# A change to a kernel

A Trainium2 kernel in raw Bass. Each change is traced through the code before it is run; then its result is given, and at the end why.

## The inputs

From the reference program:

~~~python
kernel_name = 'mk_sandwich_d1_jaxref_r4_2397e0'
~~~

The reference program's inputs, by name, type and shape:

~~~text
L0_attn_h_t: float32 [4, 2048, 512]
L0_attn_Wc: float32 [512, 128]
L0_attn_bc: float32 [128]
L0_attn_Wcq: float32 [128, 512]
L0_attn_bcq: float32 [512]
L0_attn_Wqr: float32 [128, 256]
L0_attn_bqr: float32 [256]
L0_attn_Wckv: float32 [512, 128]
L0_attn_bckv: float32 [128]
L0_attn_Wck: float32 [128, 512]
L0_attn_bck: float32 [512]
L0_attn_Wkr: float32 [512, 256]
L0_attn_bkr: float32 [256]
L0_attn_Wv: float32 [128, 512]
L0_attn_bv: float32 [512]
L0_attn_Wo: float32 [512, 512]
L0_attn_bo: float32 [512]
L0_ffn_gate_w: float32 [64, 512]
L0_ffn_gate_up_proj: float32 [64, 512, 384]
L0_ffn_down_proj: float32 [64, 192, 512]
L0_ffn_shared_gate_w: float32 [384, 512]
L0_ffn_shared_up_w: float32 [384, 512]
L0_ffn_shared_down_w: float32 [512, 384]
~~~

## The kernel

This version passes the check below. Parts that the changes do not touch are left out, as marked.

~~~python
from contextlib import ExitStack
import numpy as np
import concourse.bass as bass
from concourse import mybir
F32 = mybir.dt.float32
F32R = mybir.dt.float32r
BF16 = mybir.dt.bfloat16
I32 = mybir.dt.int32
U32 = mybir.dt.uint32
ALU = mybir.AluOpType
ACT = mybir.ActivationFunctionType
AX = mybir.AxisListType
P = 128
T = 4 * 2048
NT = T // P
D = 512
KD = D // P
H = 16
DH = 32
DR = 16
DQ = DH + DR
HS = 64
DC = 128
SCALE = 1.0 / float(np.sqrt(DQ))
E = 64
TOPK = 6
CAP = 128
I = 192
SI = 384
EPS = 1e-5
B4 = 4
NBLK = P // (2 * B4)
BIG = 1.0e30
PI = I // 2
NW = 4
G = 2
GU = SI + E // 2
C_ID, C_TRI, C_NEG, C_IOTA, C_ROW, C_TILE, C_MISS, C_END = np.cumsum([0, P, P, B4, P, 1, 1, 1]).tolist()
def constants():
    c = np.zeros((P, C_END), np.float32)
    p = np.arange(P)
    c[:, C_ID:C_ID + P] = np.eye(P)
    c[:, C_TRI:C_TRI + P] = p[:, None] <= p[None, :]
    c[:, C_NEG:C_NEG + B4] = np.where((p[:, None] // H) % B4 == np.arange(B4), 0.0, -BIG)
    c[:, C_IOTA:C_IOTA + P] = p[None, :]
    c[:, C_ROW] = p
    c[:, C_TILE] = P * p
    c[:, C_MISS] = P - T - p
    return c
class Count:
    def __init__(self, sem, per, total, n=1, place=0):
        self.sem, self.per, self.total, self.n, self.place = sem, per, total, n, place
    def at(self, t, k=None):
        k = self.per if k is None else k
        if not isinstance(t, int):
            return t * (self.per // self.n) + (k - self.place * self.per // self.n)
        m = (t - self.place) // self.n
        return min(max(m * self.per + k, 0) if m >= 0 else 0, self.total // self.n * self.per)
def settle(eng):
    eng.nop(nofuse=True)
def layer_kernel(nc, x, cst, w_lat, b_lat, w_q, b_q, w_ck, b_ck, w_v, b_v, w_o, b_o,
                 w_gu, w_sd, w_eg, w_ed, out):
    x1_d = nc.dram_tensor("x1_scratch", (T, D), F32).ap()
    xf_d = nc.dram_tensor("xf_scratch", (T + CAP, D + E), F32).ap()
    acc_d = [nc.dram_tensor(f"acc_scratch{n}", (T + CAP, D), F32).ap() for n in range(2)]
    h_d = nc.dram_tensor("h_scratch", (T, SI), F32).ap()
    v_d = nc.dram_tensor("v_scratch", (2, P, D), F32).ap()
    o_d = nc.dram_tensor("o_scratch", (2, P, D), F32).ap()
    rank_d = nc.dram_tensor("rank_scratch", (NT, E, P), BF16).ap()
    with ExitStack() as ctx:
        def sb(name, shape, dt=F32):
            return ctx.enter_context(nc.sbuf_tensor(name, shape, dt))
        with ExitStack() as early:
            wlat, wq, wck, wv = (early.enter_context(nc.sbuf_tensor(name, shape, F32R)) for name, shape in (
# ... lines 75 to 77 left out
        w_in = [Count(ctx.enter_context(nc.semaphore(f"w_in{n}")), 32, E, NW, n) for n in range(NW)]
        w1_d = w_eg.rearrange("e (p c) n -> (e p) (c n)", c=KD)
        w2_d = w_ed.rearrange("e (p c) n -> (e p) (c n)", c=2)
        def load_expert(sp, e, place):
            a, b = ((w1_d[e * P:(e + 1) * P, :], w2_d[e * PI:(e + 1) * PI, :]) if isinstance(e, int) else
                    (w1_d[bass.ts(e, P), :], w2_d[bass.ts(e, PI), :]))
            sp.dma_start(w1[:, place].rearrange("p c n -> p (c n)"), a).then_inc(w_in[place].sem, 16)
            sp.dma_start(w2[0:PI, place].rearrange("p c n -> p (c n)"), b).then_inc(w_in[place].sem, 16)
        c = sb("c", [P, C_END])
        tri = sb("tri", [P, P], BF16)
        all_ranks = sb("all_ranks", [NT, E, P], BF16)
        ranks_in = ctx.enter_context(nc.semaphore("ranks_in"))
# ... lines 90 to 92 left out
def group(ap):
    return ap.rearrange("(g p r) d -> (g p) (r d)", p=P, r=G)
def token_pipeline(nc, x, cst, w_lat, b_lat, w_q, b_q, w_ck, b_ck, w_v, b_v, w_o, b_o, w_gu,
                   x1_d, xf_d, h_d, acc_d, v_d, o_d, rank_d, wlat, wq, wck, wv, load_expert, c, tri, all_ranks, ranks_in):
    ctx = ExitStack()
    with ctx:
        def sb(name, shape, dt=F32):
            return ctx.enter_context(nc.sbuf_tensor(name, shape, dt))
        def sem(name):
            return ctx.enter_context(nc.semaphore(name))
        def count(name, per=1, n=1, place=0):
            return Count(sem(name), per, NT, n, place)
        bank = [ctx.enter_context(nc.psum_tensor(f"bank{n}", [P, 512], F32)) for n in range(2, 8)]
        score_ps = ctx.enter_context(nc.psum_tensor("score_ps", [P, 1024], F32))
        b2, b3, b4, b5, b6, b7 = (b[:] for b in bank)
        s0, s1 = score_ps[:, 0:512], score_ps[:, 512:1024]
        rank_ps = s1[0:E, 0:P]
        ident = c[:, C_ID:C_ID + P]
        mhalf = sb("mhalf", [P, 1])
        wo = sb("wo", [P, 2, KD, D], F32R)
        wgu = sb("wgu", [P, 2, KD, 2 * GU], F32R)
        blat = sb("blat", [P, 512])
        bq = sb("bq", [P, H * DQ])
        bck = sb("bck", [P, D])
# ... lines 117 to 120 left out
        xT = sb("xT", [P, 2, KD, P], F32R)
        lat = sb("lat", [P, 2 * DC])
        latT = sb("latT", [P, 2, 2, 2, P], F32R)
        q = sb("q", [P, H, HS])
        k = sb("k", [P, 2, H, HS])
        v = sb("v", [P, D])
        vbd = sb("vbd", [P, 2, NBLK, 2, DH])
        qT_all = sb("qT", [P, P, H])
        kT_all = sb("kT", [P, P, H])
        qT = qT_all[:, 0:P // 2, :]
        kT = kT_all[:, 0:P // 2, :].rearrange("p (c x) y -> p c (x y)", x=B4).rearrange("p c (h t) -> p c h t", t=B4)
        prob = sb("prob", [P, NBLK, B4, H])
        probT = sb("probT", [P, 8, P])
# ... lines 134 to 154 left out
        srec = sb("srec", [P, NBLK])
# ... lines 156 to 160 left out
        ex = sb("ex", [P, E])
        esum = sb("esum", [P, 1])
        erec = sb("erec", [P, 1])
        chosen = sb("chosen", [P, E], BF16)
        rank = sb("rank", [E, 2, P], BF16)
        qs, ks = qT_all[:].rearrange("p t h -> p (t h)"), kT_all[:].rearrange("p t h -> p (t h)")
        vs = vbd[:].rearrange("p a n b d -> p (a n b d)")
        ps, pts = prob[:].rearrange("p n t h -> p (n t h)"), probT[:].rearrange("p n t -> p (n t)")
        parts = [(qs[:, 512 * n:512 * n + 512], wlat, n, w_lat[n * P:(n + 1) * P, :]) for n in range(KD)]
        parts += [(ks[:, 0:H * DQ], wq, 0, w_q), (ks[:, 768:1280], wck, 0, w_ck), (ks[:, 1280:1792], wv, 0, w_v)]
        parts += [(vs[:, D * n:D * n + D], wo, n, w_o[n * P:(n + 1) * P, :]) for n in range(KD)]
        parts += [(stage, wgu, n, w_gu[n * P:(n + 1) * P, :])
                  for n, stage in enumerate((ps[:, 0:2 * GU], pts[:, 0:2 * GU], qs[:, 0:2 * GU], qs[:, 1024:1024 + 2 * GU]))]
        SPLIT_BEFORE = {13: 4, 14: 4}
        PART_AT = [-1] * 4 + [0] * 9 + [1] * 2
# ... lines 176 to 180 left out
        part_lo = sem("part_lo")
        scratch_init = sem("scratch_init")
        zeroed = sem("zeroed")
# ... lines 184 to 187 left out
        v_in = [count(f"v_in{n}", 32, 2, n) for n in range(2)]
# ... lines 189 to 194 left out
        rank_out = [count(f"rank_out{n}", 16, 2, n) for n in range(2)]
# ... lines 196 to 199 left out
        pe_k = count("pe_k")
# ... lines 201 to 216 left out
        a_pT = count("a_pT", 2)
# ... lines 218 to 227 left out
        d_y = count("d_y")
        d_lat = count("d_lat", 2)
        d_q = count("d_q", 2)
        d_k = count("d_k")
        d_v = count("d_v")
        d_s = count("d_s", 9)
        d_pv = count("d_pv")
        d_h = count("d_h", 4)
        d_r = count("d_r", 9)
        g_rstd = [count(f"g_rstd{n}", 2) for n in range(3)]
        g_x1 = count("g_x1")
        block = ctx.enter_context(nc.Block())
        FIRST, LOOP, LAST = -2, 8, NT + 6
        REST = NT - 2
        PAIRS = (REST - LOOP) // 2
        assert LOOP + 2 * PAIRS == REST
        def active(t):
            return not isinstance(t, int) or 0 <= t < NT
        def pipeline(eng, iteration):
            for i in range(FIRST, LOOP):
                iteration(i, i % 2)
            with eng.Fori(0, PAIRS) as r:
                for u in range(2):
                    iteration(r * 2 + (LOOP + u), (LOOP + u) % 2)
            for i in range(REST, LAST):
                iteration(i, i % 2)
        def rows(ap, t):
            return ap[t * P:(t + 1) * P, :] if isinstance(t, int) else ap[bass.ts(t, P), :]
        @block.sync
        def _(sp):
# ... lines 258 to 260 left out
            for n, (stage, _, _, src) in enumerate(parts):
                if n in SPLIT_BEFORE:
                    sp.wait_ge(part_lo, SPLIT_BEFORE[n])
                sp.dma_start(stage, src).then_inc(part_in[n], 16)
                if n == KD - 1:
                    sp.dma_start(blat[:], b_lat.partition_broadcast(P)).then_inc(latent_bias_in, 16)
            def load_ranks(a, b):
                sp.dma_start(all_ranks[a:b].rearrange("n e t -> n (e t)"),
                             rank_d[a:b].rearrange("n e t -> n (e t)")).then_inc(ranks_in, 16)
            def iteration(i, par):
# ... lines 271 to 285 left out
                if isinstance(i, int) and i == FIRST:
                    sp.wait_ge(zeroed, 2)
                    sp.dma_start(xf_d[T:T + CAP, :], zero[:]).then_inc(scratch_init, 16)
                    for a in acc_d:
# ... lines 290 to 298 left out
                if active(i - 5):
                    for a in acc_d:
                        sp.dma_start(rows(a, i - 5), zero[:, 0:D]).then_inc(acc_out.sem, 16)
                if active(i - 6):
                    sp.wait_ge(a_rank.sem, a_rank.at(i - 6))
                    settle(sp)
                    dst = rank_d[i - 6] if isinstance(i, int) else rank_d[bass.ds(i - 6, 1)].rearrange("o e t -> (o e) t")
                    sp.dma_start(dst, rank[:, par, :]).then_inc(rank_out[par].sem, 16)
                if isinstance(i, int) and i == 1:
                    sp.wait_ge(zeroed, 3)
                if active(i - 1):
                    sp.wait_ge(d_v.sem, d_v.at(i - 1))
                    sp.wait_ge(v_in[1 - par].sem, v_in[1 - par].at(i - 3))
                    sp.dma_start(v_d[1 - par], v[:]).then_inc(v_out.sem, 16)
                    sp.wait_ge(v_out.sem, v_out.at(i - 1))
                    settle(sp)
                    sp.wait_ge(pe_pv.sem, pe_pv.at(i - 3))
                    settle(sp)
                    src = v_d[1 - par].rearrange("(cg b t) (j d) -> b (t j) cg d", cg=NBLK, b=2, j=H)
                    for b in range(2):
                        sp.dma_start(vbd[64 * b:64 * b + 64, 1 - par, :, b, :], src[b]).then_inc(v_in[1 - par].sem, 16)
                if active(i - 5):
                    sp.wait_ge(d_r.sem, d_r.at(i - 5))
                    settle(sp)
                    sp.dma_start(rows(xf_d, i - 5), xf[:, 1 - par, :]).then_inc(xf_out[1 - par].sem, 16)
                    sp.wait_ge(d_h.sem, d_h.at(i - 5))
                    settle(sp)
                    sp.dma_start(rows(h_d, i - 5), h[:]).then_inc(h_out.sem, 16)
                if isinstance(i, int) and i == NT + 2:
                    for n in range(2):
                        sp.wait_ge(rank_out[n].sem, rank_out[n].at(NT - 18 + n))
                    load_ranks(0, NT - 16)
                    sp.wait_ge(pe_k.sem, pe_k.at(NT - 1))
                    for e in range(NW):
                        load_expert(sp, e, e)
            pipeline(sp, iteration)
            for n in range(2):
                sp.wait_ge(rank_out[n].sem, rank_out[n].at(NT - 2 + n))
            load_ranks(NT - 16, NT)
            sp.wait_ge(acc_out.sem, acc_out.at(NT - 1))
            sp.wait_ge(x1_out.sem, x1_out.at(NT - 1))
            sp.wait_ge(h_out.sem, h_out.at(NT - 1))
            for n in range(2):
                sp.wait_ge(xf_out[n].sem, xf_out[n].at(NT - 2 + n))
            sp.wait_ge(scratch_init, 48)
        @block.tensor
        def _(pe):
            pe.wait_ge(consts_in, 16)
            pe.wait_ge(cast_done, 1)
            def transposes(dst, srcs, done):
                for n, s in enumerate(srcs):
                    last = nc.tensor.transpose(dst[0:s.shape[1], n * P:(n + 1) * P], s, ident)
                last.then_inc(done.sem, 1)
            def product(dst, lhs, rhs, low, t, done):
                for n, (a, b) in enumerate(zip(lhs, rhs)):
                    nc.tensor.matmul(dst, a[:, 0], b[:, 0], start=(n == 0), stop=False)
                    nc.tensor.matmul(dst, a[:, 0], b[:, 1], start=False, stop=False)
                pe.wait_ge(low.sem, low.at(t))
                for n, (a, b) in enumerate(zip(lhs, rhs)):
                    last = nc.tensor.matmul(dst, a[:, 1], b[:, 0], start=False, stop=(n == len(lhs) - 1))
                last.then_inc(done.sem, 1)
            def turn(src, done, n, dst):
                transposes(dst, [src[:, 2 * m:2 * m + 2, :].rearrange("p h d -> p (h d)")
                                 for m in range(4 * n, 4 * n + 4)], done)
            def scores():
                for blk in range(NBLK // 2):
                    four = (blk // 2) * 4 + blk % 2
                    for g, r in ((0, 0), (1, 1), (1, 0), (0, 1)):
                        c4 = four + 2 * g
                        part = slice(64 * r, 64 * r + DQ)
                        at = r * 512 + blk * 64
                        last = nc.tensor.matmul(score_ps[64 * g:64 * g + 64, at:at + 64],
                                                qT[part, B4 * c4:B4 * c4 + B4, :].rearrange("p t h -> p (t h)"),
                                                kT[part, c4].rearrange("p h t -> p t h"),
                                                start=True, stop=True)
                return last
            def iteration(i, par):
# ... lines 376 to 382 left out
                if isinstance(i, int) and i == 0:
                    pe.wait_ge(part_lo, KD)
                if isinstance(i, int) and i == 1:
                    pe.wait_ge(part_lo, KD + 3)
                if isinstance(i, int) and i == 2:
                    pe.wait_ge(part_lo, len(parts))
                if active(i):
                    pe.wait_ge(a_xT.sem, a_xT.at(i))
                    pe.wait_ge(d_q.sem, d_q.at(i - 2))
                    product(b5, [xT[:, :, n, :] for n in range(KD)], [wlat[:, :, n, :] for n in range(KD)], d_xT, i, pe_lat)
                if active(i - 5):
                    pe.wait_ge(d_ln[2].sem, d_ln[2].at(i - 5))
                    pe.wait_ge(a_pT.sem, a_pT.at(i - 3, 1))
                    transposes(s0, [xf[:, 1 - par, n * P:(n + 1) * P] for n in range(KD)], pe_xfT)
                if active(i - 2):
                    pe.wait_ge(d_k.sem, d_k.at(i - 2))
                    pe.wait_ge(d_lat.sem, d_lat.at(i - 2))
                    pe.wait_ge(a_qT.sem, a_qT.at(i - 2, 4))
                    turn(k[:, par], pe_kT, 0, b3)
# ... lines 402 to 413 left out
                if active(i - 5):
                    pe.wait_ge(d_pv.sem, d_pv.at(i - 3))
                    product(b4[:, 0:GU], [xfT[:, :, n, :] for n in range(KD)], [wgu[:, :, n, GU:] for n in range(KD)],
                            d_xfT, i - 5, pe_gu)
                if active(i - 2):
                    pe.wait_ge(a_kT.sem, a_kT.at(i - 2))
                    pe.wait_ge(d_xfT.sem, d_xfT.at(i - 5))
                    pe.wait_ge(a_pT.sem, a_pT.at(i - 3))
                    pe.wait_ge(a_rank.sem, a_rank.at(i - 6))
                    settle(pe)
                    scores().then_inc(pe_s.sem, 1)
                if active(i - 3):
                    pe.wait_ge(o_in.sem, o_in.at(i - 3))
                    pe.wait_ge(a_kT.sem, a_kT.at(i - 2, 4))
                    transposes(b3, [oin[:, n * P:(n + 1) * P] for n in range(KD)], pe_oT)
# ... lines 429 to 458 left out
                if active(i - 5):
                    pe.wait_ge(d_r.sem, d_r.at(i - 5, 7))
                    pe.wait_ge(a_pT.sem, a_pT.at(i - 2))
                    nc.tensor.matmul(rank_ps, chosen[:], tri[:], start=True, stop=True).then_inc(pe_rank.sem, 1)
                if active(i - 2):
                    pe.wait_ge(a_pT.sem, a_pT.at(i - 2))
                    pe.wait_ge(d_q.sem, d_q.at(i - 1, 1))
                    pe.wait_ge(v_in[par].sem, v_in[par].at(i - 2))
                    settle(pe)
                    for n in range(8):
                        for g in range(2):
                            last = nc.tensor.matmul(b4[64 * g:64 * g + 64, n * 64:n * 64 + 64],
                                                    probT[:, n, 64 * g:64 * g + 64],
                                                    vbd[:, par, 2 * n + g].rearrange("p b d -> p (b d)"),
                                                    start=True, stop=True)
                    last.then_inc(pe_pv.sem, 1)
            pipeline(pe, iteration)
        @block.scalar
        def _(act):
            def split(i):
                for n, (stage, w, m, _) in enumerate(parts):
                    if PART_AT[n] == i:
                        act.wait_ge(part_in[n], 16)
                        nc.scalar.copy(w[:, 0, m, :], stage).then_inc(part_hi, 1)
            def copy(dst, src, done):
                nc.scalar.copy(dst, src).then_inc(done.sem, 1)
            def iteration(i, par):
                def spread(dst, src, done, n):
                    for a in range(2):
                        sv = src[64 * a:64 * a + DQ, :].rearrange("p (m r c t) -> p r m c t", m=4, r=2, t=B4)
                        for r in range(2):
                            copy(dst[64 * r:64 * r + DQ, a, 4 * n:4 * n + 4], sv[:, r], done)
                if isinstance(i, int) and i == 0:
                    for dst, src in ((bq, b_q), (bck, b_ck), (bv, b_v), (bo, b_o)):
                        act.dma_start(dst[:], src.partition_broadcast(P)).then_inc(biases_in, 16)
                if isinstance(i, int) and i in PART_AT:
                    split(i)
# ... lines 496 to 532 left out
                if active(i):
                    act.wait_ge(pe_latT.sem, pe_latT.at(i))
                    act.wait_ge(pe_k.sem, pe_k.at(i - 2))
                    copy(latT[:, par, 0].rearrange("p k t -> p (k t)"), b3[:, 0:2 * P], a_latT)
                if active(i - 2):
# ... lines 538 to 543 left out
                    act.wait_ge(pe_lat.sem, pe_lat.at(i))
                    copy(xT[:, 0].rearrange("p k t -> p (k t)"), b2, a_xT)
                if active(i - 5):
                    act.wait_ge(pe_rank.sem, pe_rank.at(i - 5))
                    act.wait_ge(rank_out[1 - par].sem, rank_out[1 - par].at(i - 7))
                    copy(rank[:, 1 - par, :], rank_ps, a_rank)
            pipeline(act, iteration)
        @block.vector
        def _(dve):
            nc.vector.memset(zero[:], 0.0).then_inc(zeroed, 1)
            nc.vector.memset(q[:], 0.0)
            nc.vector.memset(k[:], 0.0)
            nc.vector.memset(mhalf[:], -0.5)
            nc.vector.memset(lg[:, E:E + 1], -1.0e38)
            nc.vector.memset(lg[:, E + 1:E + 2], -2.0e38)
            nc.vector.memset(rep[:, 6:7], -1.0e38)
            nc.vector.memset(rep[:, 7:8], -2.0e38).then_inc(zeroed, 1)
            dve.wait_ge(consts_in, 16)
            nc.vector.tensor_copy(tri[:], c[:, C_TRI:C_TRI + P]).then_inc(cast_done, 1)
            dve.wait_ge(zeroed, 2)
            dve.wait_ge(cast_done, 1)
            def split(i):
                for n, (stage, w, m, _) in enumerate(parts):
                    if PART_AT[n] == i:
                        dve.wait_ge(part_hi, n + 1)
                        nc.vector.tensor_tensor(w[:, 1, m, :], stage, w[:, 0, m, :].bitcast(F32),
                                                ALU.subtract).then_inc(part_lo, 1)
            def stats(n, src, t):
                nc.vector.bn_stats(st[n][:], src).then_inc(d_ln[n].sem, 1)
                dve.wait_ge(d_ln[n].sem, d_ln[n].at(t, 1))
                dve.wait_ge(g_rstd[n].sem, g_rstd[n].at(t - 1))
                settle(dve)
                nc.vector.bn_aggr(mv[n][:], st[n][:]).then_inc(d_ln[n].sem, 1)
            def normalise(n, dst, src, t):
                dve.wait_ge(g_rstd[n].sem, g_rstd[n].at(t))
                nc.vector.tensor_scalar(dst, src, mv[n][:, 0:1], rstd[n][:, 0:1], ALU.subtract,
                                        ALU.mult).then_inc(d_ln[n].sem, 1)
            def low_part(dst, src, done):
                nc.vector.tensor_tensor(dst[:, 1].rearrange("p k t -> p (k t)"), src,
                                        dst[:, 0].bitcast(F32).rearrange("p k t -> p (k t)"),
                                        ALU.subtract).then_inc(done.sem, 1)
            def gated(i, n, b):
                dve.wait_ge(a_th.sem, a_th.at(i - 5, n + 1))
                dve.wait_ge(h_out.sem, h_out.at(i - 6))
                nc.vector.scalar_tensor_tensor(th[:, n, :], th[:, n, :], 1.0, b[:, 0:I], ALU.add,
                                               ALU.mult).then_inc(d_h.sem, 1)
                if n == 0:
                    dve.wait_ge(a_gate.sem, a_gate.at(i - 6))
                    dve.wait_ge(d_r.sem, d_r.at(i - 6))
                nc.vector.tensor_copy(lg[:, n * 32:n * 32 + 32], b[:, 2 * I:GU]).then_inc(d_r.sem, 1)
                dve.wait_ge(d_h.sem, d_h.at(i - 5, 2 * n + 1))
                nc.vector.scalar_tensor_tensor(h[:, n * I:(n + 1) * I], th[:, n, :], 0.5, b[:, I:2 * I], ALU.mult,
                                               ALU.mult).then_inc(d_h.sem, 1)
            def iteration(i, par):
# ... lines 598 to 700 left out
                if active(i - 5):
                    dve.wait_ge(a_gate.sem, a_gate.at(i - 5))
                    nc.vector.reciprocal(erec[:], esum[:]).then_inc(d_r.sem, 1)
                    dve.wait_ge(d_r.sem, d_r.at(i - 5, 8))
                    nc.vector.tensor_scalar(xf[:, 1 - par, D:D + E], ex[:], erec[:, 0:1], None, ALU.mult).then_inc(d_r.sem, 1)
                if active(i - 2):
                    dve.wait_ge(a_exp.sem, a_exp.at(i - 2))
                    nc.vector.tensor_reduce(ssum[:], prob[:].rearrange("p n t h -> p n (t h)"), AX.X,
                                            ALU.add).then_inc(d_s.sem, 1)
                    dve.wait_ge(d_s.sem, d_s.at(i - 2, 8))
                    dve.wait_ge(d_pv.sem, d_pv.at(i - 3))
                    nc.vector.reciprocal(srec[:], ssum[:]).then_inc(d_s.sem, 1)
                if active(i - 2):
                    dve.wait_ge(pe_pv.sem, pe_pv.at(i - 2))
                    dve.wait_ge(o_out.sem, o_out.at(i - 3))
                    dve.wait_ge(d_s.sem, d_s.at(i - 2))
                    nc.vector.tensor_tensor(o[:].rearrange("p (n d) -> p n d", d=DH),
                                            b4[:].rearrange("p (n d) -> p n d", d=DH),
                                            srec[:].unsqueeze(2).broadcast_to([P, NBLK, DH]), ALU.mult).then_inc(d_pv.sem, 1)
            pipeline(dve, iteration)
        @block.gpsimd
        def _(pool):
            pool.wait_ge(zeroed, 2)
            def root(n, t):
                pool.wait_ge(d_ln[n].sem, d_ln[n].at(t, 2))
                settle(pool)
                nc.gpsimd.tensor_scalar(ve[n][:], mv[n][:, 1:2], EPS, None, ALU.add).then_inc(g_rstd[n].sem, 1)
                pool.wait_ge(g_rstd[n].sem, g_rstd[n].at(t, 1))
                nc.gpsimd.tensor_tensor(rstd[n][:], ve[n][:], mhalf[:], ALU.pow).then_inc(g_rstd[n].sem, 1)
            def iteration(i, par):
                if active(i + 1):
                    root(0, i + 1)
                if active(i - 4):
                    root(2, i - 4)
                if isinstance(i, int) and i == 0:
                    pool.wait_ge(part_lo, 11)
                    nc.gpsimd.memset(vbd[:], 0.0).then_inc(zeroed, 1)
                if active(i - 3):
                    root(1, i - 3)
                    pool.wait_ge(d_ln[1].sem, d_ln[1].at(i - 3))
                    pool.wait_ge(xres_in.sem, xres_in.at(i - 3))
                    pool.wait_ge(x1_out.sem, x1_out.at(i - 4))
                    pool.wait_ge(d_ln[2].sem, d_ln[2].at(i - 4))
                    nc.gpsimd.tensor_tensor(x1[:], yn[:], xres[:], ALU.add).then_inc(g_x1.sem, 1)
            pipeline(pool, iteration)
def experts_and_norm(nc, w1, w2, w_in, load_expert, xf_d, h_d, acc_d, x1_d, w_sd, out, c, tri, rank, ranks_in):
    with ExitStack() as ctx:
        def sb(name, shape, dt=F32):
            return ctx.enter_context(nc.sbuf_tensor(name, shape, dt))
        def count(name, per=1, n=1, place=0):
            return Count(ctx.enter_context(nc.semaphore(name)), per, E, n, place)
        rowsT_ps, hidT_ps, out_ps, ends_ps = (ctx.enter_context(nc.psum_tensor(f"e_ps{n}", [P, 512], F32))[:]
                                             for n in range(4))
        gu_bank = [ctx.enter_context(nc.psum_tensor(f"e_gu{n}", [P, 512], F32))[:] for n in range(2)]
        gu_ps = [b[:, 0:2 * I] for b in gu_bank]
        find_ps = [ctx.enter_context(nc.psum_tensor(f"e_find{n}", [P, 256], F32))[:] for n in range(2)]
# ... lines 757 to 784 left out
        NR = 8
# ... lines 786 to 792 left out
        setup = ctx.enter_context(nc.semaphore("setup"))
# ... lines 794 to 798 left out
        e_out = count("e_out")
# ... lines 800 to 810 left out
        def tiles(name, per=1):
            return Count(ctx.enter_context(nc.semaphore(name)), per, NT)
        def groups(name, per=1, n=1, place=0):
            return Count(ctx.enter_context(nc.semaphore(name)), per, NG, n, place)
        NG = NT // G
        wsd_in = ctx.enter_context(nc.semaphore("wsd_in"))
        wsd_hi = ctx.enter_context(nc.semaphore("wsd_hi"))
        wsd_lo = ctx.enter_context(nc.semaphore("wsd_lo"))
        ready = ctx.enter_context(nc.semaphore("f_ready"))
# ... lines 820 to 832 left out
        FIRST, LOOP, LAST = -5, 6, E + 1
        ROUNDS = (E - 5 - LOOP) // NW
        REST = LOOP + ROUNDS * NW
        assert REST + 5 <= E
        def active(e):
            return not isinstance(e, int) or 0 <= e < E
        def pipeline(eng, iteration):
            for j in range(FIRST, LOOP):
                iteration(j, j % NW)
            with eng.Fori(0, ROUNDS) as r:
                for u in range(NW):
                    iteration(r * NW + (LOOP + u), (LOOP + u) % NW)
            for j in range(REST, LAST):
                iteration(j, j % NW)
        def ring(eng, body):
            for u in range(NR):
                body(u, u)
            with eng.Fori(1, NG // NR - 1) as r:
                for u in range(NR):
                    body(r * NR + u, u)
            for u in range(NR):
                body(NG - NR + u, u)
        def rows(ap, t):
            return ap[t * P:(t + 1) * P, :] if isinstance(t, int) else ap[bass.ts(t, P), :]
        @block.sync
        def _(sp):
            with sp.Fori(1, E // NW) as r:
                for u in range(NW):
                    sp.wait_ge(e_out.sem, e_out.at((r - 1) * NW + u))
                    settle(sp)
                    load_expert(sp, r * NW + u, u)
            def load_hidden(g, u):
                sp.dma_start(hid_rows[:, u], rows(group(h_d), g)).then_inc(h_in[u].sem, 16)
            def load_residual(g, u):
                sp.dma_start(res[:, u], rows(group(x1_d), g)).then_inc(res_in[u].sem, 16)
            def load_routed(g, u):
                for dst, a in zip((acc[:, u], acc2[u]), acc_d):
                    sp.dma_start(dst, rows(group(a[0:T, :]), g)).then_inc(acc_in[u].sem, 16)
            sp.dma_start(wsd_raw[:], w_sd.rearrange("(c p) n -> p c n", p=P)).then_inc(wsd_in, 16)
            for u in range(NR):
                load_hidden(u, u)
                load_residual(u, u)
            for n in range(2):
                sp.wait_ge(added[n].sem, added[n].at(E - 2 + n))
            for u in range(NR):
                load_routed(u, u)
            def refill(g, u):
                if not isinstance(g, int) or g + NR < NG:
                    sp.wait_ge(p_hT.sem, p_hT.at(g * 2 + 1))
                    settle(sp)
                    load_hidden(g + NR, u)
                    sp.wait_ge(g_sum.sem, g_sum.at(g))
                    settle(sp)
                    load_routed(g + NR, u)
                    sp.wait_ge(out_done[u].sem, out_done[u].at(g))
                    settle(sp)
                    load_residual(g + NR, u)
            ring(sp, refill)
        @block.tensor
        def _(pe):
            pe.wait_ge(ranks_in, 32)
            nc.tensor.matmul(ends_ps[0:NT, 0:E], tri[0:NT, 0:NT], rank[:, :, P - 1], start=True, stop=True).then_inc(setup, 1)
            def of(ap, e):
                return ap[:, e, :] if isinstance(e, int) else ap[:, bass.ds(e, 1), :].rearrange("n o t -> n (o t)")
# ... lines 897 to 936 left out
            def turn(g, u, n):
                pe.wait_ge(h_in[u].sem, h_in[u].at(g))
                pe.wait_ge(v_hT.sem, v_hT.at(g * 2 + (n - 2)))
                for m in range(SI // P):
                    last = nc.tensor.transpose(hT_ps[n][:, m * P:(m + 1) * P],
                                               hid_rows[:, u, n * SI + m * P:n * SI + (m + 1) * P], ident)
                last.then_inc(p_hT.sem, 1)
            def down(g, n):
                pe.wait_ge(s_hT.sem, s_hT.at(g * 2 + n))
                pe.wait_ge(v_y.sem, v_y.at(g * 2 + (n - 2), 1))
                for m in range(SI // P):
                    nc.tensor.matmul(sh_ps[n], hT[:, n, 0, m, :], wsd[:, 0, m, :], start=(m == 0), stop=False)
                    nc.tensor.matmul(sh_ps[n], hT[:, n, 0, m, :], wsd[:, 1, m, :], start=False, stop=False)
                pe.wait_ge(v_hT.sem, v_hT.at(g * 2 + n))
                for m in range(SI // P):
                    last = nc.tensor.matmul(sh_ps[n], hT[:, n, 1, m, :], wsd[:, 0, m, :], start=False,
                                            stop=(m == SI // P - 1))
                last.then_inc(p_sh.sem, 1)
            def body(g, u):
                turn(g, u, 1)
                down(g, 0)
                if not isinstance(g, int) or g + 1 < NG:
                    turn(g + 1, (u + 1) % NR, 0)
                down(g, 1)
# ... lines 961 to 966 left out
        def _(act):
            def iteration(j, place):
                par = place % 2
                if active(j - 1):
                    act.wait_ge(e_hT.sem, e_hT.at(j - 1))
                    act.wait_ge(e_out.sem, e_out.at(j - 2))
                    nc.scalar.copy(hidT[:].rearrange("p c s -> p (c s)"), hidT_ps[0:PI, 0:2 * P]).then_inc(ea_hT.sem, 1)
                if active(j + 1):
                    act.wait_ge(e_xT.sem, e_xT.at(j + 1))
                    act.wait_ge(e_gu.sem, e_gu.at(j - 1))
                    nc.scalar.copy(xgT[:, 1 - par].rearrange("p k s -> p (k s)"), rowsT_ps).then_inc(ea_xT.sem, 1)
                if active(j - 1):
                    act.wait_ge(e_out.sem, e_out.at(j - 1))
                    act.wait_ge(added[1 - par].sem, added[1 - par].at(j - 1 - NW))
                    nc.scalar.copy(eo[:, (place - 1) % NW, :], out_ps).then_inc(ea_out.sem, 1)
                if active(j):
                    act.wait_ge(e_gu.sem, e_gu.at(j))
                    act.wait_ge(ed_h.sem, ed_h.at(j - 2))
                    nc.scalar.activation(tanh[:, par, :], gu_ps[par][:, 0:I], ACT.Tanh, scale=0.5).then_inc(ea_tanh.sem, 1)
                if isinstance(j, int) and j == E - 1:
                    act.wait_ge(wsd_in, 16)
                    nc.scalar.copy(wsd[:, 0], wsd_raw[:]).then_inc(wsd_hi, 1)
            pipeline(act, iteration)
            def high_part(g, n):
                act.wait_ge(p_hT.sem, p_hT.at(g * 2 + n))
                act.wait_ge(p_sh.sem, p_sh.at(g * 2 + (n - 2)))
                nc.scalar.copy(hT[:, n, 0].rearrange("p k t -> p (k t)"), hT_ps[n][:, 0:SI]).then_inc(s_hT.sem, 1)
            def normalise(g, u):
                act.wait_ge(roots.sem, roots.at(g))
                settle(act)
                for n in range(G):
                    dst = acc[:, u, n * D:(n + 1) * D]
                    nc.scalar.activation(dst, dst, ACT.Identity, bias=shift[:, u % 2, n:n + 1],
                                         scale=rstd[:, u % 2, n:n + 1]).then_inc(a_norm.sem, 1)
            def store(g, u):
                act.wait_ge(g_sum.sem, g_sum.at(g))
                settle(act)
                act.dma_start(rows(group(out), g), res[:, u]).then_inc(out_done[u].sem, 16)
            def body(g, u):
                high_part(g, 1)
                if not isinstance(g, int) or g + 1 < NG:
                    high_part(g + 1, 0)
                if not isinstance(g, int) or g > 0:
                    normalise(g - 1, (u - 1) % NR)
                if not isinstance(g, int) or g > 1:
                    store(g - 2, (u - 2) % NR)
            high_part(0, 0)
            ring(act, body)
            normalise(NG - 1, NR - 1)
            for g in range(NG - 2, NG):
                store(g, g % NR)
            for u in range(NR):
                act.wait_ge(out_done[u].sem, out_done[u].at(NG - NR + u))
        @block.vector
        def _(dve):
# ... lines 1022 to 1030 left out
            def column(ap, e):
                return ap[:, e:e + 1] if isinstance(e, int) else ap[:, bass.ds(e, 1)]
            def iteration(j, place):
# ... lines 1034 to 1056 left out
                if active(j + 4):
# ... lines 1058 to 1062 left out
                    nc.vector.tensor_scalar(miss[:], at[:, P + 2:P + 3], -1.0, miss_at, ALU.add,
                                            ALU.mult).then_inc(ed_idx.sem, 1)
                    dve.wait_ge(ed_idx.sem, ed_idx.at(j + 4, 1))
                    nc.vector.tensor_scalar(at[:, 0:P], at[:, 0:P], left[:, 0:1], None, ALU.is_le).then_inc(ed_idx.sem, 1)
# ... lines 1067 to 1071 left out
                if active(j + 5):
                    dve.wait_ge(e_find.sem, e_find.at(j + 4))
                    nc.vector.tensor_scalar(sel[:], iota[0:NT], column(first[:], j + 5), None,
                                            ALU.is_ge).then_inc(ed_sel.sem, 1)
                    dve.wait_ge(ed_sel.sem, ed_sel.at(j + 5, 1))
                    settle(dve)
                    nc.vector.scalar_tensor_tensor(sel[:], iota[0:NT], column(end[:], j + 5), sel[:],
                                                   ALU.is_lt, ALU.mult).then_inc(ed_sel.sem, 1)
                if isinstance(j, int) and j == E - 1:
                    dve.wait_ge(wsd_hi, 1)
                    nc.vector.tensor_tensor(wsd[:, 1], wsd_raw[:], wsd[:, 0].bitcast(F32), ALU.subtract).then_inc(wsd_lo, 1)
            pipeline(dve, iteration)
            def low_part(g, n):
                dve.wait_ge(s_hT.sem, s_hT.at(g * 2 + n))
                nc.vector.tensor_tensor(hT[:, n, 1].rearrange("p k t -> p (k t)"), hT_ps[n][:, 0:SI],
                                        hT[:, n, 0].bitcast(F32).rearrange("p k t -> p (k t)"),
                                        ALU.subtract).then_inc(v_hT.sem, 1)
# ... lines 1089 to 1102 left out
            def body(g, u):
                low_part(g, 1)
                total(g, u, 0)
                if not isinstance(g, int) or g + 1 < NG:
                    low_part(g + 1, 0)
                total(g, u, 1)
# ... lines 1109 to 1111 left out
        def _(pool):
            def iteration(j, place):
                par = place % 2
                if active(j + 3):
                    pool.wait_ge(ed_gidx.sem, ed_gidx.at(j + 3))
                    pool.wait_ge(e_xT.sem, e_xT.at(j - 1))
                    pool.wait_ge(ed_gate.sem, ed_gate.at(j - 1))
                    settle(pool)
                    nc.gpsimd.indirect_dma_start(xg[:, (place + 3) % NW, :], None, xf_d, bass.IndirectOffsetOnAxis(
                        gidx[:, (place + 3) % NW, :].bitcast(U32), 0)).then_inc(x_got[(place + 3) % NW].sem, 16)
                if active(j - 1):
                    pool.wait_ge(ea_out.sem, ea_out.at(j - 1))
                    pool.wait_ge(ed_sidx.sem, ed_sidx.at(j - 1))
                    pool.wait_ge(added[1 - par].sem, added[1 - par].at(j - 3))
                    settle(pool)
                    nc.gpsimd.indirect_dma_start(acc_d[1 - par], bass.IndirectOffsetOnAxis(
                        sidx[:, (place - 1) % NW, :].bitcast(U32), 0), eo[:, (place - 1) % NW, :], None,
                        compute_op=ALU.add).then_inc(added[1 - par].sem, 16)
            pipeline(pool, iteration)
            for n in range(2):
                pool.wait_ge(added[n].sem, added[n].at(E - 2 + n))
            pool.wait_ge(ready, 1)
            def invert(g, u):
                k = u % 2
                pool.wait_ge(v_y.sem, v_y.at(g * 2 + 1))
                pool.wait_ge(a_norm.sem, a_norm.at(g - 2))
                settle(pool)
                nc.gpsimd.tensor_scalar(ve[:], mv[:, k, :, 1], EPS, None, ALU.add).then_inc(roots.sem, 1)
                pool.wait_ge(roots.sem, roots.at(g, 1))
                nc.gpsimd.tensor_tensor(rstd[:, k], ve[:], mhalf[:], ALU.pow).then_inc(roots.sem, 1)
                pool.wait_ge(roots.sem, roots.at(g, 2))
                nc.gpsimd.tensor_tensor(shift[:, k], mv[:, k, :, 0], rstd[:, k], ALU.mult).then_inc(roots.sem, 1)
                pool.wait_ge(roots.sem, roots.at(g, 3))
                settle(pool)
                nc.gpsimd.tensor_scalar(shift[:, k], shift[:, k], -1.0, None, ALU.mult).then_inc(roots.sem, 1)
            def residual(g, u):
                pool.wait_ge(res_in[u].sem, res_in[u].at(g))
                for n in range(G):
                    pool.wait_ge(a_norm.sem, a_norm.at(g, n + 1))
                    settle(pool)
                    r = res[:, u, n * D:(n + 1) * D]
                    nc.gpsimd.tensor_tensor(r, acc[:, u, n * D:(n + 1) * D], r, ALU.add).then_inc(g_sum.sem, 1)
            def body(g, u):
                if not isinstance(g, int) or g > 0:
                    residual(g - 1, (u - 1) % NR)
                invert(g, u)
            ring(pool, body)
            residual(NG - 1, NR - 1)
def kernel(**inputs):
# ... lines 1161 to 1163 left out
    at, ff = (lambda n: a["L0_attn_" + n]), (lambda n: a["L0_ffn_" + n])
# ... lines 1165 to 1179 left out
    args = [nc.dram_tensor(n, v.shape, mybir.dt.from_np(v.dtype), kind="ExternalInput").ap() for n, v in arrays.items()]
    out = nc.dram_tensor("out", (T, D), F32, kind="ExternalOutput").ap()
# ... lines 1182 to 1185 left out
~~~

## The check

Each version is built for the chip and then run in the instruction-level simulator with its race detector on. The run must end, and the outputs must be finite and agree with the reference within bounds. A version can fail by a data race, a semaphore race, a deadlock, NaN or inf, wrong values, a read of memory that it has not written, or a refusal by the build. The simulator fills memory that was never written with NaN and refuses most reads of bytes that still belong to an earlier tile.

## Change 1, to the kernel above

~~~diff
--- before.py
+++ after.py
@@ -107,6 +107,7 @@
         b2, b3, b4, b5, b6, b7 = (b[:] for b in bank)
         s0, s1 = score_ps[:, 0:512], score_ps[:, 512:1024]
         rank_ps = s1[0:E, 0:P]
+        pv_ps = (b4[:, 0:256], s0[:, 0:256])
         ident = c[:, C_ID:C_ID + P]
         mhalf = sb("mhalf", [P, 1])
         wo = sb("wo", [P, 2, KD, D], F32R)
@@ -124,7 +125,8 @@
         q = sb("q", [P, H, HS])
         k = sb("k", [P, 2, H, HS])
         v = sb("v", [P, D])
-        vbd = sb("vbd", [P, 2, NBLK, 2, DH])
+        v_all = sb("vbd", [P, 4 * D])
+        vbd = v_all[:, 0:2 * D].rearrange("p (a n d) -> p a n d", a=2, d=DH)
         qT_all = sb("qT", [P, P, H])
         kT_all = sb("kT", [P, P, H])
         qT = qT_all[:, 0:P // 2, :]
@@ -164,7 +166,7 @@
         chosen = sb("chosen", [P, E], BF16)
         rank = sb("rank", [E, 2, P], BF16)
         qs, ks = qT_all[:].rearrange("p t h -> p (t h)"), kT_all[:].rearrange("p t h -> p (t h)")
-        vs = vbd[:].rearrange("p a n b d -> p (a n b d)")
+        vs = v_all[:]
         ps, pts = prob[:].rearrange("p n t h -> p (n t h)"), probT[:].rearrange("p n t -> p (n t)")
         parts = [(qs[:, 512 * n:512 * n + 512], wlat, n, w_lat[n * P:(n + 1) * P, :]) for n in range(KD)]
         parts += [(ks[:, 0:H * DQ], wq, 0, w_q), (ks[:, 768:1280], wck, 0, w_ck), (ks[:, 1280:1792], wv, 0, w_v)]
@@ -231,7 +233,7 @@
         d_k = count("d_k")
         d_v = count("d_v")
         d_s = count("d_s", 9)
-        d_pv = count("d_pv")
+        d_pv = count("d_pv", 2)
         d_h = count("d_h", 4)
         d_r = count("d_r", 9)
         g_rstd = [count(f"g_rstd{n}", 2) for n in range(3)]
@@ -239,6 +241,7 @@
         block = ctx.enter_context(nc.Block())
         FIRST, LOOP, LAST = -2, 8, NT + 6
         REST = NT - 2
+        DIRECT = 8
         PAIRS = (REST - LOOP) // 2
         assert LOOP + 2 * PAIRS == REST
         def active(t):
@@ -302,10 +305,13 @@
                 if active(i - 6):
                     sp.wait_ge(a_rank.sem, a_rank.at(i - 6))
                     settle(sp)
-                    dst = rank_d[i - 6] if isinstance(i, int) else rank_d[bass.ds(i - 6, 1)].rearrange("o e t -> (o e) t")
+                    if isinstance(i, int) and i - 6 >= NT - DIRECT:
+                        dst = all_ranks[i - 6:i - 5]
+                    else:
+                        dst = rank_d[i - 6] if isinstance(i, int) else rank_d[bass.ds(i - 6, 1)].rearrange("o e t -> (o e) t")
                     sp.dma_start(dst, rank[:, par, :]).then_inc(rank_out[par].sem, 16)
                 if isinstance(i, int) and i == 1:
-                    sp.wait_ge(zeroed, 3)
+                    sp.wait_ge(part_lo, KD + 3 + KD)
                 if active(i - 1):
                     sp.wait_ge(d_v.sem, d_v.at(i - 1))
                     sp.wait_ge(v_in[1 - par].sem, v_in[1 - par].at(i - 3))
@@ -316,7 +322,7 @@
                     settle(sp)
                     src = v_d[1 - par].rearrange("(cg b t) (j d) -> b (t j) cg d", cg=NBLK, b=2, j=H)
                     for b in range(2):
-                        sp.dma_start(vbd[64 * b:64 * b + 64, 1 - par, :, b, :], src[b]).then_inc(v_in[1 - par].sem, 16)
+                        sp.dma_start(vbd[64 * b:64 * b + 64, 1 - par], src[b]).then_inc(v_in[1 - par].sem, 16)
                 if active(i - 5):
                     sp.wait_ge(d_r.sem, d_r.at(i - 5))
                     settle(sp)
@@ -328,13 +334,13 @@
                     for n in range(2):
                         sp.wait_ge(rank_out[n].sem, rank_out[n].at(NT - 18 + n))
                     load_ranks(0, NT - 16)
-                    sp.wait_ge(pe_k.sem, pe_k.at(NT - 1))
-                    for e in range(NW):
-                        load_expert(sp, e, e)
+                if isinstance(i, int) and i == NT + 3:
+                    for n in range(2):
+                        sp.wait_ge(rank_out[n].sem, rank_out[n].at(NT - DIRECT - 2 + n))
+                    load_ranks(NT - 16, NT - DIRECT)
             pipeline(sp, iteration)
             for n in range(2):
                 sp.wait_ge(rank_out[n].sem, rank_out[n].at(NT - 2 + n))
-            load_ranks(NT - 16, NT)
             sp.wait_ge(acc_out.sem, acc_out.at(NT - 1))
             sp.wait_ge(x1_out.sem, x1_out.at(NT - 1))
             sp.wait_ge(h_out.sem, h_out.at(NT - 1))
@@ -392,7 +398,7 @@
                     product(b5, [xT[:, :, n, :] for n in range(KD)], [wlat[:, :, n, :] for n in range(KD)], d_xT, i, pe_lat)
                 if active(i - 5):
                     pe.wait_ge(d_ln[2].sem, d_ln[2].at(i - 5))
-                    pe.wait_ge(a_pT.sem, a_pT.at(i - 3, 1))
+                    pe.wait_ge(d_pv.sem, d_pv.at(i - 3))
                     transposes(s0, [xf[:, 1 - par, n * P:(n + 1) * P] for n in range(KD)], pe_xfT)
                 if active(i - 2):
                     pe.wait_ge(d_k.sem, d_k.at(i - 2))
@@ -466,11 +472,13 @@
                     pe.wait_ge(v_in[par].sem, v_in[par].at(i - 2))
                     settle(pe)
                     for n in range(8):
-                        for g in range(2):
-                            last = nc.tensor.matmul(b4[64 * g:64 * g + 64, n * 64:n * 64 + 64],
-                                                    probT[:, n, 64 * g:64 * g + 64],
-                                                    vbd[:, par, 2 * n + g].rearrange("p b d -> p (b d)"),
-                                                    start=True, stop=True)
+                        for b in range(2):
+                            for g in range(2):
+                                h = (b + g) % 2
+                                last = nc.tensor.matmul(pv_ps[h][64 * g:64 * g + 64, n * DH:n * DH + DH],
+                                                        probT[64 * h:64 * h + 64, n, 64 * g:64 * g + 64],
+                                                        vbd[64 * h:64 * h + 64, par, 2 * n + g],
+                                                        start=True, stop=True)
                     last.then_inc(pe_pv.sem, 1)
             pipeline(pe, iteration)
         @block.scalar
@@ -547,6 +555,11 @@
                     act.wait_ge(pe_rank.sem, pe_rank.at(i - 5))
                     act.wait_ge(rank_out[1 - par].sem, rank_out[1 - par].at(i - 7))
                     copy(rank[:, 1 - par, :], rank_ps, a_rank)
+                if isinstance(i, int) and i == NT + 2:
+                    act.wait_ge(pe_k.sem, pe_k.at(NT - 1))
+                    settle(act)
+                    for e in range(NW):
+                        load_expert(act, e, e)
             pipeline(act, iteration)
         @block.vector
         def _(dve):
@@ -714,9 +727,11 @@
                     dve.wait_ge(pe_pv.sem, pe_pv.at(i - 2))
                     dve.wait_ge(o_out.sem, o_out.at(i - 3))
                     dve.wait_ge(d_s.sem, d_s.at(i - 2))
-                    nc.vector.tensor_tensor(o[:].rearrange("p (n d) -> p n d", d=DH),
-                                            b4[:].rearrange("p (n d) -> p n d", d=DH),
-                                            srec[:].unsqueeze(2).broadcast_to([P, NBLK, DH]), ALU.mult).then_inc(d_pv.sem, 1)
+                    for b in range(2):
+                        nc.vector.tensor_tensor(o[:].rearrange("p (n b d) -> p b n d", b=2, d=DH)[:, b],
+                                                pv_ps[b].rearrange("p (n d) -> p n d", d=DH),
+                                                srec[:].rearrange("p (n b) -> p b n", b=2)[:, b].unsqueeze(2).broadcast_to(
+                                                    [P, NBLK // 2, DH]), ALU.mult).then_inc(d_pv.sem, 1)
             pipeline(dve, iteration)
         @block.gpsimd
         def _(pool):
@@ -732,9 +747,6 @@
                     root(0, i + 1)
                 if active(i - 4):
                     root(2, i - 4)
-                if isinstance(i, int) and i == 0:
-                    pool.wait_ge(part_lo, 11)
-                    nc.gpsimd.memset(vbd[:], 0.0).then_inc(zeroed, 1)
                 if active(i - 3):
                     root(1, i - 3)
                     pool.wait_ge(d_ln[1].sem, d_ln[1].at(i - 3))
@@ -856,11 +868,6 @@
             return ap[t * P:(t + 1) * P, :] if isinstance(t, int) else ap[bass.ts(t, P), :]
         @block.sync
         def _(sp):
-            with sp.Fori(1, E // NW) as r:
-                for u in range(NW):
-                    sp.wait_ge(e_out.sem, e_out.at((r - 1) * NW + u))
-                    settle(sp)
-                    load_expert(sp, r * NW + u, u)
             def load_hidden(g, u):
                 sp.dma_start(hid_rows[:, u], rows(group(h_d), g)).then_inc(h_in[u].sem, 16)
             def load_residual(g, u):
@@ -872,6 +879,11 @@
             for u in range(NR):
                 load_hidden(u, u)
                 load_residual(u, u)
+            with sp.Fori(1, E // NW) as r:
+                for u in range(NW):
+                    sp.wait_ge(e_out.sem, e_out.at((r - 1) * NW + u))
+                    settle(sp)
+                    load_expert(sp, r * NW + u, u)
             for n in range(2):
                 sp.wait_ge(added[n].sem, added[n].at(E - 2 + n))
             for u in range(NR):
@@ -983,7 +995,7 @@
                     act.wait_ge(e_gu.sem, e_gu.at(j))
                     act.wait_ge(ed_h.sem, ed_h.at(j - 2))
                     nc.scalar.activation(tanh[:, par, :], gu_ps[par][:, 0:I], ACT.Tanh, scale=0.5).then_inc(ea_tanh.sem, 1)
-                if isinstance(j, int) and j == E - 1:
+                if isinstance(j, int) and j == 2:
                     act.wait_ge(wsd_in, 16)
                     nc.scalar.copy(wsd[:, 0], wsd_raw[:]).then_inc(wsd_hi, 1)
             pipeline(act, iteration)
@@ -1077,7 +1089,7 @@
                     settle(dve)
                     nc.vector.scalar_tensor_tensor(sel[:], iota[0:NT], column(end[:], j + 5), sel[:],
                                                    ALU.is_lt, ALU.mult).then_inc(ed_sel.sem, 1)
-                if isinstance(j, int) and j == E - 1:
+                if isinstance(j, int) and j == 2:
                     dve.wait_ge(wsd_hi, 1)
                     nc.vector.tensor_tensor(wsd[:, 1], wsd_raw[:], wsd[:, 0].bitcast(F32), ALU.subtract).then_inc(wsd_lo, 1)
             pipeline(dve, iteration)
~~~

### Trace

1. The diff in order.
- `pv_ps`: columns 0:256 of bank `b4` and of `s0`.
- `v_all` is [P, 2048]; `vbd` is its first 1024 columns as [P, 2, 16, 32]; `vs` covers `v_all`.
- `d_pv` counts 2 per tile. `DIRECT = 8`.
- SP: ranks of tiles 56..63 go into `all_ranks`; the wait at i == 1 becomes `part_lo` 11; `vbd` loads lose the `b` axis; `load_ranks` is split at NT+2 and NT+3; `load_expert` leaves SP.
- PE: `transposes(s0, ...)` waits `d_pv`; PV becomes K=64 products.
- ACT: `load_expert` at NT+2. DVE: two `o` products. Pool: the memset of `vbd` goes.
- Experts: the weight refill follows the hidden and residual loads; the `wsd` split moves to j == 2.

2. Layout of `v_all`. Old `vbd` held 2*16*2*32 = 2048 floats, as `v_all` does, so space is unchanged. The four `wo` stages fill 4*512 = 2048 columns. `vbd` uses 2*16*32 = 1024. The source `b (t j) cg d` gives [64, 16, 32], and the destination `vbd[64*b:64*b+64, 1-par]` is [64, 16, 32]. Partition 64b+16t+j, block cg, holds token 8cg+4b+t, head j, as before.

3. Are zeros still needed? The old product contracted all 128 partitions, and the zeros removed the other half. The new one contracts `64*h:64*h+64` on both operands, so only loaded data enters. The memset's third `zeroed` increment had one printed waiter, the SP line now replaced. The other waits ask for 2, which DVE supplies with its first and last memset.

4. Can the first `vbd` load overwrite a `wo` stage still being read? `vs` stages are parts 7..10. `part_lo` is raised in part order by DVE, so 11 = `KD + 3 + KD` means parts 0..10 are subtracted, and each subtraction waited on `part_hi` n+1, so ACT has read that stage too. PART_AT puts 13 parts at i ≤ 0, so 11 is reached before SP needs it. This closes both the race and a possible hang.

5. PV arithmetic. Old column n*64+32b+d on rows 64g used block 2n+g, half b. New `pv_ps[h]` column 32n+d uses block 2n+g, half h. Over b, g, `h=(b+g)%2` visits h0g0, h1g1, h1g0, h0g1, all four pairs. The output view `(n b d) -> b n d` puts half b at n*64+32b, and `srec` `(n b)` picks 2n+b, the old divisor. Each DVE product is [P, 8, 32], with one PSUM input. The values agree.

6. PE tiles. The Trainium skill's PSUM page warns that different row tiles must not write one bank together. Row half h=0 writes only `b4`, h=1 only `s0`; within a bank only column halves differ. Each output has its own columns with `start=True`. Cleared bits cannot hurt groups that are one matmul long.

7. `s0` before PV: the score product, then transposed probabilities, occupy `score_ps`. PV waits `a_pT.at(i-2)`, both counts, so the copies out have finished. ACT may be reading `rank_ps`, which lies in `s1`, another bank.

8. `s0` after PV: who writes it next while DVE reads it for `o`? At i = 10, `transposes(s0...)` waits `d_pv.at(7)` = 16, both products of tile 7, and `scores()` follows on PE. At i = 65 the transposes are active too. At i = 3 and 4 `active(i - 5)` is false, so the first `s0` writer is `scores()` for tile 1 or 2. Its printed waits are `a_kT`, `d_xfT.at(-2)`, `a_pT.at(0)` and `a_rank`; none names `d_pv.at(0)`.

9. Can another wait carry that order? At i = 3 PE passes `d_xT.at(3)` inside `product(b5...)` before `scores()`. DVE is one program in order, and tile 0's `o` products are the last items of its iteration 2. If DVE's `d_xT(3)` stands in iteration 3, that wait covers tile 0. ACT writes `a_xT` near the end of an iteration, after its `pe_lat.at(i)` wait, which makes a next-iteration subtraction plausible. The deciding DVE lines (partly left out: iteration) are not printed, nor are PE's other waits there. This place stays open; only two trips depend on it.

10. The count of `d_pv`. `.at(t)` without k scales with per: the printed waits in xfT, gu and `srec` mean both products. For `srec`, reciprocal t waits for both reads of t-1. A symbolic t gives 2t+2, matching.

11. Ranks. `rank[:, par, :]` is [64, 128]; `all_ranks[i-6:i-5]` is [1, 64, 128], 8192 elements each, both BF16. The destination is one partition and its 64 rows of 128 run along it, so dim 0 alone selects the partition. The shapes differ by a leading 1; whether the builder balances them is not printed. At i = NT+3, `rank_out[0].at(54)` = 448 and `rank_out[1].at(55)` = 448. Could a later store supply part of that? Tile 56's copy on ACT waits `rank_out` for tile 54, and its store follows the copy, so no. Rows 48..55 are therefore in DRAM. The direct tiles 56..63 write other partitions, and SP waits `at(62)` and `at(63)` before its program ends. `ranks_in` receives 16+16 = 32, which PE awaits.

12. `load_expert` on ACT at i = 66: it keeps `pe_k.at(63)` and adds a settle. PE reaches that without anything ACT issues later, since ACT's iteration 66 work precedes it. The queue is HWDGE, legal for a plain copy. `w_in[place]` gets 32 per expert; expert 4 is loaded after `e_out` of expert 0, whose products consumed the first 32, so the two queues' increments do not mix.

13. Experts block. The refill loop still runs e = 4..63, now behind 17 loads that wait on nothing. `added` waits still follow. `wsd_raw` is issued first, so ACT's `wsd_in` is met. At j = 2 ACT copies the high part and DVE, after its own work for j = 2, waits `wsd_hi`. ACT's earlier j = 2 waits ask for `e_gu` 2 and `ed_h` 0, which DVE's earlier work feeds, so there is no circle in the printed lines. Nothing printed rewrites `wsd_raw`.

14. Weighing: arithmetic, staging, counts and row tiles close. Remaining are the `s0` overwrite at i = 3 and 4, which would be a data race if `d_xT` were issued earlier on DVE, and the leading-1 shape. The riskiest new access is DVE's read of `s0`; `pe.wait_ge(d_pv.sem, d_pv.at(i - 3))` orders it in every trip from i = 5, and the low-part wait on `d_xT` probably does before that. The forecast is a pass, with a data race as the main alternative.

Verdict before the run: it passes the check (chance of passing: 69 in 100).

### Result

The version failed with a data race.

~~~text
PsumBankConflict: PSUM bank conflict (core 0): PE WRITE(score_ps) and the earlier DVE READ(score_ps) both use PSUM bank 6, partitions 0-31, and nothing orders them: the earlier instruction is DVE instruction #68 and engine PE is only synchronized with DVE instructions through #64.
Prior Instruction I-4318 : DVE TensorTensor out=[dt.float32@o_set+32:[[512, 128], [64, 8], [1, 32]]] in=[dt.float32@score_ps_set:[[1024, 128], [1, 256]], dt.float32@srec_set+1:[[16, 128], [2, 8], [0, 32]]] op=AluOpType.mult  update:S[d_pv]++1
Current Instruction I-982 :  PE Matmult out=[dt.float32@score_ps_set:[[1024, 64], [1, 64]]] in=[dt.float32@kT_set:[[2048, 48], [1, 4], [4, 16]], dt.float32@qT_set:[[2048, 48], [1, 64]]] start_tensor_calc=True stop_tensor_calc=True tile_size=(64, 64) tile_position=(0, 0) 
~~~

## Trying a fix

Step 8 found it: PE's first `scores()` matmul overwrites bank 6 while DVE #68, the `b=1` product reading `score_ps`, is unordered; PE knows DVE only through #64. A repair must put `d_pv.at(i - 3)` before `scores()`, covering trips 3 and 4.

~~~diff
--- before.py
+++ after.py
@@ -427,4 +427,5 @@
                     pe.wait_ge(a_pT.sem, a_pT.at(i - 3))
                     pe.wait_ge(a_rank.sem, a_rank.at(i - 6))
+                    pe.wait_ge(d_pv.sem, d_pv.at(i - 3))
                     settle(pe)
                     scores().then_inc(pe_s.sem, 1)
~~~

At i = 3 and 4 the wait asks for 2 and 4, both `o` products of tiles 0 and 1, so `s0` is free. At i = 2 it asks for 0; from i = 5 it repeats the wait before `transposes(s0, ...)`. DVE issues those products in its previous iteration, likely without needing PE's current `scores()`, so no circle is expected. A fault in the moved weight loads or left-out users of `b4` could still show, but a pass is more likely. Chance of passing: 86 in 100.

The patched version passed the check.

The run confirms that the added `d_pv` wait before `scores()` orders the reported conflict, and no second failure showed in this check; the patched version was not run on a chip. It cures the fault and keeps all of change 1. From i = 5 to 65 the wait repeats the one before `transposes(s0, ...)`; at i = 3 and 4 it gives up any overlap of `scores()` with the `o` products.

## Why change 1 failed

The deciding rule is in the message and the Trainium skill's page on PSUM: a TensorE write and a VectorE read of one bank and quadrant must be ordered. Before the change PV wrote only `b4`, so DVE's `o` product read nothing in `score_ps`, and `a_pT.at(i - 3)` covered ACT's copies of the previous tile's transposed probabilities out of it.

On a chip an overlap raises `PSUM_COLLISION` and corrupts reads, so harm is possible there (not run).

The trace in hindsight. Step 8 found the exact place. Step 9 left it open but leaned on the supposition that `d_xT.at(3)` is raised in DVE's iteration 3 after tile 0's products, and step 14 turned that into "probably does".

The printed ACT code leans the other way. The copy `copy(xT[:, 0]..., b2, a_xT)` follows `pe_lat.at(i)`, so it likely prepares the tile after i within iteration i. A subtraction fed by it can also run in iteration i, before the `o` products that close that iteration. The remark in step 9 that this late copy makes a next-iteration subtraction plausible drew the weaker inference. A wait borrowed from another buffer could not be counted as cover while the DVE lines that raise it were not printed.

Step 6 treated row tiles only within PV. `scores()` with r = 0 also follows, into `s0`, PV's products from rows 64:128, and the added `d_pv` wait orders that too. The leading-1 shape, left open in step 11, stands in the patched version and is accepted.

To carry over. When a change places a result in a bank that another stage uses, check that every next writer of that bank, in the quadrants that the new reader touches, is ordered after that reader, by its own wait or through others, including the first trips of a software pipeline where a guarded block that carries the wait is still inactive.
